# A change to a kernel

A Trainium2 kernel in raw Bass. Each change is traced through the code before it is run; then its result is given, and at the end why.

## The inputs

From the reference program:

~~~python
kernel_name = 'mk_xattn_ffn_d2_seqx_r4_5bd88a'
~~~

The reference program's inputs, by name, type and shape:

~~~text
x: float32 [4, 1024, 256]
ctx_768: float32 [4, 64, 192]
L0_xattn_w_q: float32 [256, 1024]
L0_xattn_w_kv: float32 [192, 2048]
L0_xattn_w_out: float32 [1024, 256]
L0_xattn_b_out: float32 [256]
L0_ffn_w_gate: float32 [768, 256]
L0_ffn_w_up: float32 [768, 256]
L0_ffn_w_down: float32 [256, 768]
L1_xattn_Wq: float32 [256, 1024]
L1_xattn_Wk: float32 [192, 1024]
L1_xattn_Wv: float32 [192, 1024]
L1_xattn_Wo: float32 [1024, 256]
L1_xattn_bo: float32 [256]
L1_xattn_q_down: float32 [256, 32]
L1_xattn_q_up: float32 [32, 1024]
L1_xattn_q_alpha: float32 [1]
L1_xattn_k_down: float32 [192, 32]
L1_xattn_k_up: float32 [32, 1024]
L1_xattn_k_alpha: float32 [1]
L1_xattn_v_down: float32 [192, 32]
L1_xattn_v_up: float32 [32, 1024]
L1_xattn_v_alpha: float32 [1]
L1_xattn_o_down: float32 [1024, 32]
L1_xattn_o_up: float32 [32, 256]
L1_xattn_o_alpha: float32 [1]
L1_xattn_Wk_ipa: float32 [192, 1024]
L1_xattn_Wv_ipa: float32 [192, 1024]
L1_ffn_Wr: float32 [256, 8]
L1_ffn_br: float32 [8]
L1_ffn_W1: float32 [8, 256, 1024]
L1_ffn_b1: float32 [8, 1024]
L1_ffn_W2: float32 [8, 1024, 256]
L1_ffn_b2: float32 [8, 256]
~~~

## The kernel

This version passes the check below. Parts that the changes do not touch are left out, as marked.

~~~python
from contextlib import ExitStack
import concourse.bass as bass
from concourse import mybir
F32 = mybir.dt.float32
I16 = mybir.dt.int16
I32 = mybir.dt.int32
U16 = mybir.dt.uint16
U32 = mybir.dt.uint32
F16 = mybir.dt.float16
ALU = mybir.AluOpType
ACT = mybir.ActivationFunctionType
AX = mybir.AxisListType
RMAX = bass.bass_isa.ReduceOp.max
P = 128
B, S, D = 4, 1024, 256
T = B * S
NT = T // P
# ... lines 18 to 25 left out
FF, QB = 768, 32
# ... lines 27 to 30 left out
HT = HID // P
WN = D * HID // P
TR = 2 * P
CAP = T + TR
ROW = D + 4
# ... lines 36 to 51 left out
    def sb(self, name, shape, dt=F32):
        return self.ctx.enter_context(self.nc.sbuf_tensor(f"{self.tag}_{name}", shape, dt))
    def ps(self, name, shape, dt=F32):
        return self.ctx.enter_context(self.nc.psum_tensor(f"{self.tag}_{name}", shape, dt))
    def sem(self, name):
        sem = self.kept.enter_context(self.nc.semaphore(f"{self.tag}_{name}"))
        self.taken.append(sem)
        return sem
    def block(self):
        return self.ctx.enter_context(self.nc.Block())
def need(eng, sem, n):
    if not (isinstance(n, int) and n <= 0):
        eng.wait_ge(sem, n)
# ... lines 65 to 74 left out
def prepare_first(nc, tag, w, ctx_in, ctxT, ident, M, VW, unscale, x, x_res, stats, x_in, place):
    RING = 6
    OWN, KEYS = 2 + NP // 2, 2 * NP
    with Scope(nc, tag) as s:
# ... lines 79 to 97 left out
        def _(sp):
# ... lines 99 to 104 left out
            for g, sem in enumerate(x_in):
                sp.dma_start(x_res[:, PER * g:PER * g + PER, :],
# ... lines 107 to 109 left out
        def _(pool):
            nc.gpsimd.memset(ident[:, :], 0.0).then_inc(idz, 1)
            pool.wait_ge(idz, 1)
            nc.gpsimd.affine_select(out=ident[:, :], in_=ident[:, :], compare_op=ALU.not_equal, fill=1.0,
# ... lines 114 to 119 left out
        def _(pe):
# ... lines 121 to 131 left out
            for r in range(2):
                b = bank()
                nc.tensor.transpose(ring[:, b, 0:P], crow[:, r, 0:P], ident[:, :])
                nc.tensor.transpose(ring[0:C1, b, P:2 * P], crow[:, r, P:C], ident[:, :]).then_inc(made, 1)
            pe.wait_ge(q_in, 16)
            for g in range(NP // 2):
                b = bank()
                for i in range(2):
                    for t in range(2):
                        last = nc.tensor.transpose(ring[:, b, i * D + t * P:i * D + (t + 1) * P],
                                                   wq[:, t, (2 * g + i) * P:(2 * g + i + 1) * P], ident[:, :])
# ... lines 143 to 188 left out
        def _(dve):
            def statistics(t):
                if t % PER == 0:
                    dve.wait_ge(x_in[t // PER], 16)
                nc.vector.bn_stats(stats[:, t, :], x_res[:, t, :])
# ... lines 194 to 243 left out
def prepare_folded(nc, tag, fold, ident, M, VW, unscale, stats, mv, rstd, nmr):
# ... lines 245 to 247 left out
    with Scope(nc, tag) as s:
# ... lines 249 to 272 left out
        def _(pe):
# ... lines 274 to 281 left out
            for t in range(DT):
                last = nc.tensor.transpose(ring[0:RANK, b, t * P:(t + 1) * P], down[:, t, :], ident[:, :])
            last.then_inc(made, 1)
            for g in range(2):
                b = bank()
                for t in range(4):
                    last = nc.tensor.transpose(ring[0:RANK, b, t * P:(t + 1) * P], odown[:, 4 * g + t, :], ident[:, :])
                last.then_inc(made, 1)
            pe.wait_ge(moved, 1)
            for g in range(GB):
                b = bank()
                for i in range(2):
                    at = slice((2 * g + i) * P, (2 * g + i + 1) * P)
                    for t in range(DT):
                        part = ring[:, b, i * D + t * P:i * D + (t + 1) * P]
                        nc.tensor.matmul(part, wq[:, t, at], ident[:, :], start=True, stop=False)
# ... lines 298 to 322 left out
        def _(dve):
# ... lines 324 to 361 left out
            nc.vector.scalar_tensor_tensor(out=nmr[:, :], in0=mv[:, :, 0], scalar=-1.0, in1=rstd[:, :],
# ... lines 363 to 436 left out
def rstd_of(nc, tag, stats, mv, rstd, nmr=None):
    with Scope(nc, tag) as s:
# ... lines 439 to 442 left out
        def _(dve):
# ... lines 444 to 450 left out
            if nmr is not None:
                dve.wait_ge(c, 1)
                nc.vector.scalar_tensor_tensor(out=nmr[:, :], in0=mv[:, :, 0], scalar=-1.0, in1=rstd[:, :],
# ... lines 454 to 466 left out
def attention(nc, tag, groups, bias_in, x_res, mv, rstd, nmr, stats, ident, M, VW, unscale, experts_w=None, ssq=None, w1=None, totals=None,
# ... lines 468 to 471 left out
    with Scope(nc, tag) as s:
# ... lines 473 to 479 left out
        bias = s.sb("bias", [P, D])
# ... lines 481 to 494 left out
        if quant:
            NB = FF * D // (P * QB)
            qw = quant["w"]
            bam, bsc, brs = (s.sb(n, [P, 3, NB]) for n in ("bam", "bsc", "brs"))
# ... lines 499 to 503 left out
        def tile(buf, t):
            return buf[:, bass.ds(t, 1), :].rearrange("p o d -> p (o d)")
# ... lines 506 to 508 left out
        def _(sp):
            sp.dma_start(bias[:, :], bias_in.unsqueeze(0).to_broadcast([P, D])).then_inc(bias_s, 16)
# ... lines 511 to 514 left out
            def load_half(m, e, h):
# ... lines 516 to 518 left out
                sp.dma_start(half[b][:, :].rearrange("p (t n) -> p t n", n=src.shape[2]),
                             src[bass.ds(e, 1), h * rows:(h + 1) * rows, :].rearrange("o (t p) n -> p (o t) n", p=P)
# ... lines 521 to 540 left out
        def _(pe):
# ... lines 542 to 546 left out
            def turn_x(t, j):
# ... lines 548 to 550 left out
                for d in range(DT):
                    last = nc.tensor.transpose(ps_xT[:, d * P:(d + 1) * P], xn[:, j, d * P:(d + 1) * P], ident[:, :])
                last.then_inc(xT_r, 1)
            def scores(t, j):
# ... lines 555 to 560 left out
                for c in range(2):
                    for n, (d, (a, b)) in enumerate((d, p) for d in range(DT) for p in parts):
                        last = nc.tensor.matmul(ps_s[j][:, c * CH:(c + 1) * CH], a[:, d, :],
                                                b[:, d, bass.ds(off + c * CH, CH)],
                                                start=(n == 0), stop=(n == 3 * DT - 1))
                last.then_inc(sc_r, 1)
            def turn_probs(t, j):
                pe.wait_ge(prob_r, t + 1)
                for g in range(2):
                    need(pe, phi_r, 2 * (t - 1) + g + 1)
                    need(pe, plo_r, 2 * (t - 1) + g + 1)
                    for n in range(4 * g, 4 * g + 4):
                        last = nc.tensor.transpose(ps_p[:, n, :], sc[j][:, 2 * n:2 * n + 2, :], ident[:, :])
                    last.then_inc(pT_r, 1)
            def output(t, j):
# ... lines 576 to 580 left out
                for n in range(NP):
                    for i, (a, b) in enumerate(((pT_hi, v[0]), (pT_hi, v[1]), (pT_lo, v[0]))):
                        last = nc.tensor.matmul(ps_y[:, 0:D], a[j][:, n, :], b[:, bass.ds(off + n * D, D)],
# ... lines 584 to 600 left out
        def _(act):
            def norm(t, j):
                need(act, xT_r, t - 1)
                nc.scalar.activation(xn[:, j, :], tile(x_res, t), ACT.Identity, bias=nmr[:, bass.ds(t, 1)],
                                     scale=rstd[:, bass.ds(t, 1)]).then_inc(xn_r, 1)
# ... lines 606 to 621 left out
            def squares(e, m, h):
# ... lines 623 to 628 left out
                out = part[:, :] if m else w1[0][:, bass.ds(e, 1), h * (WN // 2):(h + 1) * (WN // 2)].rearrange("p a n -> p (a n)")
                nc.scalar.activation(out, part[:, :], ACT.Square, accum_out=ssq[:, bass.ds(2 * m * E + 2 * e + h, 1)]
                                     ).then_inc(ssq_r, 1)
            def high_w(e, h):
                act.wait_ge(scale_r, e + 1)
                nc.scalar.activation(w1[0][:, bass.ds(e, 1), h * (WN // 2):(h + 1) * (WN // 2)].rearrange("p a n -> p (a n)"),
# ... lines 635 to 663 left out
        def _(dve):
# ... lines 665 to 687 left out
            def residual(t):
                dve.wait_ge(y_r, t + 1)
                dve.wait_ge(xb_r, t + 1)
                nc.vector.scalar_tensor_tensor(out=tile(x_res, t), in0=ps_y[:, 0:D], scalar=unscale[:, 1:2],
                                               in1=tile(x_res, t), op0=ALU.mult, op1=ALU.add).then_inc(res_r, 1)
            def statistics(t):
                dve.wait_ge(res_r, t + 1)
                nc.vector.bn_stats(tile(stats, t), tile(x_res, t))
            def scale_of(e):
                dve.wait_ge(ssq_r, 4 * e + 3)
                nc.vector.tensor_tensor(bm[:, :], ssq[:, bass.ds(2 * e, 1)], ssq[:, bass.ds(2 * e + 1, 1)],
                                        ALU.add).then_inc(bm_r, 1)
            def total(e):
# ... lines 701 to 703 left out
                nc.vector.tensor_scalar(totals[:, bass.ds(e, 1)], ps_xT[:, D:D + 1], 1e-30, None, ALU.max).then_inc(chain, 1)
            def scale_a(e):
                dve.wait_ge(whi_r, 2 * e + 1)
                dve.wait_ge(chain, 3 * e + 1)
                nc.vector.tensor_scalar(scale1[:, :].bitcast(I32), totals[:, bass.ds(e, 1)].bitcast(I32), 24, 23,
# ... lines 709 to 715 left out
            def low_w(g, h):
                e = g - 1
                dve.wait_ge(whi_r, 2 * g + h)
                part = [w[:, bass.ds(e, 1), h * (WN // 2):(h + 1) * (WN // 2)].rearrange("p a n -> p (a n)") for w in w1]
                nc.vector.scalar_tensor_tensor(out=part[1], in0=half[h][:, :], scalar=scale1[:, 0:1], in1=part[0],
                                               op0=ALU.mult, op1=ALU.subtract).then_inc(wlo_r, 1)
            def levels(i, part):
                half = slice(part % 2 * NB // 2, (part % 2 + 1) * NB // 2)
                wi, am, sc, rs = qw[i][:, half, :], bam[:, i, half], bsc[:, i, half], brs[:, i, half]
                per = [P, NB // 2, QB]
# ... lines 726 to 793 left out
        def _(pool):
# ... lines 795 to 805 left out
            def add_bias(t):
                pool.wait_ge(xn_r, t + 1)
                nc.gpsimd.tensor_tensor(tile(x_res, t), tile(x_res, t), bias[:, :], ALU.add).then_inc(xb_r, 1)
# ... lines 809 to 822 left out
def quantise_input(nc, x_res, stats, mv, rstd, nmr, scale_x, inv, xT, ident, w, up, WgT, WuT, WdT):
    TC = CH // P
    NM = 9
    with Scope(nc, "qx") as s:
# ... lines 827 to 843 left out
        def _(act):
            def high(m):
                i, (hi, lo) = parts(m)
                act.wait_ge(made, m + 1)
                nc.scalar.activation(hi, banked(m), ACT.Copy, scale=up[:, i:i + 1]).then_inc(high_r, 1)
            def norm(g):
                need(act, t_r, g - 1)
                need(act, am_r, g - 1)
                for i in range(TC):
                    t = TC * g + i
                    last = nc.scalar.activation(xn[g % 2][:, i, :], x_res[:, t, :], ACT.Identity,
                                                bias=nmr[:, t:t + 1], scale=rstd[:, t:t + 1])
                last.then_inc(xn_r, 1)
            high(0)
            high(1)
            act.wait_ge(ve_r, 1)
            nc.scalar.activation(sd[:, :], ve[:, :], ACT.Sqrt).then_inc(sd_r, 1)
            high(2)
            act.wait_ge(nmr_r, 1)
            for g in range(NC):
                norm(g)
                if g + 3 < NM:
                    high(g + 3)
            for m in range(NC + 3, NM):
                high(m)
        @block.tensor
        def _(pe):
            def turn_w(m):
# ... lines 872 to 874 left out
                for a in range(2):
                    for b in range(2):
# ... lines 877 to 880 left out
                        last = nc.tensor.transpose(ring[:, m % 4, (2 * a + b) * P:(2 * a + b + 1) * P], blk, ident[:, :])
                last.then_inc(made, 1)
            def turn_x(g):
                pe.wait_ge(xn_r, g + 1)
                need(pe, e_r, g - 1)
                for d in range(DT):
                    for i in range(TC):
                        last = nc.tensor.transpose(ps[g % 2][:, d, i * P:(i + 1) * P],
                                                   xn[g % 2][:, i, d * P:(d + 1) * P], ident[:, :])
# ... lines 890 to 897 left out
        def _(dve):
# ... lines 899 to 920 left out
            nc.vector.scalar_tensor_tensor(out=nmr[:, :], in0=mv[:, :, 0], scalar=-1.0, in1=rstd[:, :],
# ... lines 922 to 940 left out
def gated_mlp(nc, x_res, stats, scale_x, inv, xT, xq, WgT, WuT, WdT, un, up_dram, gate, fold, l1, ctxT, room, used):
# ... lines 942 to 944 left out
    with Scope(nc, "gm") as s:
# ... lines 946 to 980 left out
        with Scope(nc, "gu") as z:
# ... lines 982 to 993 left out
            def _(pe):
                def half(w, h, c0, mm):
                    for o in range(h * HF, h * HF + HF):
                        n = 0
                        for d in range(DT):
                            for a, b in ((w[0], xq[0]), (w[1], xq[0]), (w[0], xq[1])):
                                last = nc.tensor.matmul(ps[:, o, :], a[:, d, o * P:(o + 1) * P], b[:, d, bass.ds(c0, CH)],
# ... lines 1001 to 1247 left out
                dve.wait_ge(gall, 1)
                nc.vector.tensor_scalar(sc[:, 6:7], sc[:, SU:SU + 1], sc[:, SP:SP + 1], None, ALU.mult).then_inc(c, 1)
                dve.wait_ge(c, 1)
                nc.vector.tensor_scalar(sc[:, 7:8], allr[:, 0:1], sc[:, 6:7], 1.0 / QACT, ALU.mult, ALU.mult).then_inc(c, 1)
                dve.wait_ge(c, 2)
                nc.vector.tensor_scalar(sc[:, 7:8], sc[:, 7:8], 1e-12, None, ALU.max).then_inc(c, 1)
                dve.wait_ge(c, 3)
                nc.vector.reciprocal(sc[:, IG:IG + 1], sc[:, 7:8]).then_inc(c, 1)
                dve.wait_ge(c, 4)
                nc.vector.tensor_scalar(sc[:, IG:IG + 1], sc[:, IG:IG + 1], sc[:, 6:7], None, ALU.mult)
                nc.vector.tensor_scalar(sc[:, 7:8], sc[:, 7:8], un[:, 2:3], None, ALU.mult)
            @block.gpsimd
            def _(pool):
                pool.wait_ge(gred, 1)
                nc.gpsimd.partition_all_reduce(allr[:, 0:1], red[:, 0:1], P, RMAX).then_inc(gall, 1)
        with Scope(nc, "gd") as z:
            lv_r, ohi_r, olo_r, mm, ev = (z.sem(n) for n in ("lv_r", "ohi_r", "olo_r", "mm", "ev"))
            lv = [x[:, :].bitcast(I16) for x in stg]
            hi = [xq[0][:, j, 0:FT * CH] for j in range(2)]
            lo = [xq[1][:, j, 0:FT * CH] for j in range(2)]
            block = z.block()
            TC = CH // P
            @block.gpsimd
            def _(pool):
                pool.wait_ge(lv_r, 4)
                nc.gpsimd.memset(fold["Kd"], 0.0).then_inc(fold["clear"], 1)
            @block.sync
            def _(sp):
                done = 0
                for dst, src, end in fold["in_order"]:
                    if -(-end // (FT * CH)) > done:
                        done = -(-end // (FT * CH))
                        sp.wait_ge(lv_r, done)
                    sp.dma_start(dst, src).then_inc(fold["in"], 16)
            @block.scalar
            def _(act):
                def whole(k):
                    need(act, olo_r, k - 1)
                    nc.scalar.activation(lv[k % 2], gate[:, k * FT * CH:(k + 1) * FT * CH], ACT.Copy,
                                         scale=sc[:, IG:IG + 1]).then_inc(lv_r, 1)
                def high(k):
                    act.wait_ge(lv_r, k + 1)
                    need(act, mm, TC * (k - 1))
                    nc.scalar.copy(hi[k % 2], lv[k % 2]).then_inc(ohi_r, 1)
                whole(0)
                for k in range(NC):
                    if k + 1 < NC:
                        whole(k + 1)
                    high(k)
            @block.vector
            def _(dve):
                def rest(k):
                    dve.wait_ge(ohi_r, k + 1)
                    nc.vector.tensor_tensor(lo[k % 2], lv[k % 2], hi[k % 2], ALU.subtract).then_inc(olo_r, 1)
                def residual(t):
                    dve.wait_ge(mm, t + 1)
                    nc.vector.scalar_tensor_tensor(out=x_res[:, t, :], in0=ps[:, t % TC, 0:D], scalar=sc[:, 7:8],
                                                   in1=x_res[:, t, :], op0=ALU.mult, op1=ALU.add).then_inc(ev, 1)
                def statistics(t):
                    dve.wait_ge(ev, t + 1)
                    nc.vector.bn_stats(stats[:, t, :], x_res[:, t, :])
                rest(0)
                for k in range(NC):
                    if k + 1 < NC:
                        rest(k + 1)
                    for t in range(TC * k, TC * k + TC):
                        residual(t)
                        if t:
                            statistics(t - 1)
                statistics(NT - 1)
            @block.tensor
            def _(pe):
                for k in range(NC):
                    pe.wait_ge(olo_r, k + 1)
                    for i in range(TC):
                        need(pe, ev, TC * (k - 1) + i + 1)
                        for o in range(FT):
                            at = slice(o * CH + i * P, o * CH + (i + 1) * P)
                            for n, (a, b) in enumerate(((hi, WdT[0]), (hi, WdT[1]), (lo, WdT[0]))):
                                last = nc.tensor.matmul(ps[:, i, 0:D], a[k % 2][:, at], b[:, o, :],
# ... lines 1328 to 1340 stand in the diff
        idx = s.sb("idx", [P, TK, 8], U32)
        idf = s.sb("idf", [P, TK, 2])
        oh = s.sb("oh", [P, 2, TK, E])
        ind, tot, incl = s.sb("ind", [P, TK, E]), s.sb("tot", [P, TK, E]), s.sb("incl", [P, TK, E])
        run = s.sb("run", [P, E])
        ones = s.sb("ones", [P, P])
# ... lines 1347 to 1353 stand in the diff
        bm, bmr = s.sb("bm", [P, 2, E]), s.sb("bmr", [P, 2, E])
        wpow = s.sb("wpow", [P, 2, E])
        wsc = s.sb("wsc", [P, 2, E])
        hp, hs = s.sb("hp", [P, E]), s.sb("hs", [P, E])
        pad = s.sb("pad", [P, ROW])
        ntf, nti, jump = s.sb("ntf", [P, E]), s.sb("nti", [P, E], I32), s.sb("jump", [P, E])
        cum = s.sb("cum", [P, E])
        tid = s.sb("tid", [P, NTL])
        ge = s.sb("ge", [P, NTL, E])
        tf = s.sb("tf", [P, 2, NTL])
        cnt = s.sb("cnt", [P, E], I32)
        ps_t = [s.ps(f"ps_t{j}", [P, CH]) for j in range(2)]
        ps_r = [s.ps(f"ps_r{j}", [P, CH]) for j in range(2)]
        ps_c = [s.ps(f"ps_c{j}", [P, CH]) for j in range(2)]
        (cst, xn_r, t_r, xt_r, sc_mm, sc_r, c, e_r, d_r, b1_t, b1_c, ind_r, rank_mm, cnt_r, padded,
# ... lines 1369 to 1375 stand in the diff
        CONSTS = 10
# ... lines 1377 to 1382 stand in the diff
                src = w["L1_ffn_W2"]
                rows = src.shape[1] // 2
                need(sp, wlo_r, q - NS + 1)
                sp.dma_start(stage[q % NS][:, :].rearrange("p (t n) -> p t n", n=src.shape[2]),
                             src[q // 2, (q % 2) * rows:(q % 2 + 1) * rows, :].rearrange("(t p) n -> p t n", p=P)
                             ).then_inc(half_in[q % NS], 16)
            for q in range(NS):
                load_half(q)
            for g in range(B):
                sp.dma_start(acc[g * S:(g + 1) * S, :].rearrange("(p t) d -> p t d", p=P),
                             x_res[:, g * NT // B:(g + 1) * NT // B, :]).then_inc(acc_in, 16)
            for q in range(NS, 2 * E):
                load_half(q)
            sp.wait_ge(cst, CONSTS)
            for q in range(TR // P):
                sp.dma_start(xs[E * CAP + q * P:E * CAP + (q + 1) * P, :], pad[:, :]).then_inc(padded, 16)
            sp.wait_ge(cnt_r, 1)
            for e in range(E):
                n = nc.sync.value_load(cnt[0:1, e:e + 1], min_val=0, max_val=T)
                for q in range(TR // P):
                    sp.dma_start(xs[bass.ds(n + (e * CAP + q * P), P), :], pad[:, :]).then_inc(padded, 16)
            sp.wait_ge(padded, 16 * (E + 1) * (TR // P))
            sp.wait_ge(acc_in, 16 * 4)
        @block.gpsimd
        def _(pool):
            g = nc.gpsimd
            g.iota(eid[:, :], pattern=[[1, E]], base=0, channel_multiplier=0,
                   allow_small_or_imprecise_dtypes=True).then_inc(cst, 1)
            g.iota(base[:, :], pattern=[[CAP, E]], base=0, channel_multiplier=0,
                   allow_small_or_imprecise_dtypes=True).then_inc(cst, 1)
            g.iota(tid[:, :], pattern=[[1, NTL]], base=0, channel_multiplier=0,
                   allow_small_or_imprecise_dtypes=True).then_inc(cst, 1)
            g.iota(tok[:, :].bitcast(I32), pattern=[[S, B], [1, NT // B]], base=0, channel_multiplier=NT // B).then_inc(cst, 1)
            g.memset(ones[:, :], 1.0).then_inc(cst, 1)
            g.memset(pad[:, 0:ROW - 1], 0.0).then_inc(cst, 1)
            g.iota(pad[:, ROW - 1:ROW].bitcast(I32), pattern=[[0, 1]], base=T, channel_multiplier=1).then_inc(cst, 1)
            g.memset(tri[:, :], 1.0).then_inc(cst, 1)
            pool.wait_ge(cst, 8)
            g.affine_select(out=tri[:, :], in_=tri[:, :], compare_op=ALU.is_gt, fill=0.0, base=0,
                            pattern=[[1, P]], channel_multiplier=-1).then_inc(cst, 1)
            g.memset(run[:, :], 0.0).then_inc(cst, 1)
            pool.wait_ge(bm_r, 1)
            g.partition_all_reduce(bmr[:, :, :], bm[:, :, :], P, RMAX).then_inc(bmr_r, 1)
            last_row = g.to_reg(E * CAP - 1)
            for t in range(NT):
# ... lines 1428 to 1438 stand in the diff
            nc.tensor.transpose(ps_c[0][:, 0:E * HT], b1r[:, :], ident[0:E * HT, 0:E * HT]).then_inc(b1_t, 1)
            def turn(t):
                pe.wait_ge(xn_r, t + 1)
# ... lines 1442 to 1448 stand in the diff
                pe.wait_ge(xt_r, t + 1)
                if i == 0:
                    need(pe, sc_r, c - 1)
                for d in range(DT):
                    last = nc.tensor.matmul(ps_r[c % 2][:, i * E:(i + 1) * E], xt[t % 2][:, d, :], wr[:, d, :],
                                            start=(d == 0), stop=(d == DT - 1))
                last.then_inc(sc_mm, 1)
            def rank(c):
                pe.wait_ge(ind_r, c + 1)
                if c == 0:
                    pe.wait_ge(cst, CONSTS)
                    pe.wait_ge(b1_c, 1)
                nc.tensor.matmul(ps_c[0][:, 0:TK * E], tri[:, :], ind[:, :, :], start=True, stop=True).then_inc(rank_mm, 1)
                nc.tensor.matmul(ps_c[1][:, 0:TK * E], ones[:, :], ind[:, :, :], start=True, stop=True).then_inc(rank_mm, 1)
            for t in range(NT):
                turn(t)
                if t:
                    score(t - 1)
                if t % TK == 2 and t > TK:
                    rank(t // TK - 1)
            score(NT - 1)
            rank(NK - 1)
        @block.scalar
# ... lines 1472 to 1479 stand in the diff
                need(act, sc_mm, t - 1)
                nc.scalar.copy(xt[t % 2][:, :, :], ps_t[t % 2][:, 0:D].rearrange("p (d n) -> p d n", d=DT)).then_inc(xt_r, 1)
            def high(q):
                act.wait_ge(half_in[q % NS], 16 * (q // NS + 1))
                nc.scalar.activation(half_of(0, q), stage[q % NS][:, :], ACT.Copy,
                                     scale=wsc[:, 1, q // 2:q // 2 + 1]).then_inc(whi_r, 1)
            def ratio(c):
                act.wait_ge(d_r, c + 1)
                nc.scalar.activation(wt[:, 1, :], wt[:, 0, :], ACT.Exp).then_inc(e_r, 1)
            norm(0)
            for t in range(NT):
                if t + 1 < NT:
                    norm(t + 1)
                copy(t)
# ... lines 1494 to 1503 stand in the diff
            v = nc.vector
            dve.wait_ge(r_in, 48)
            dve.wait_ge(b1_t, 1)
            v.tensor_copy(b1T[:, :], ps_c[0][:, 0:E * HT]).then_inc(b1_c, 1)
            dve.wait_ge(b1_c, 1)
            halves = ssq[:, 2 * E:4 * E].rearrange("p (e h) -> p e h", h=2)
            v.tensor_tensor(bm[:, 0, :], halves[:, :, 0], halves[:, :, 1], ALU.add)
            v.tensor_reduce(bm[:, 1, :], b1T[:, :].rearrange("p (e t) -> p e t", e=E), AX.X, ALU.max,
                            apply_absolute_value=True).then_inc(bm_r, 1)
            n = [0]
            def then(ins):
                n[0] += 1
                ins.then_inc(c, 1)
                dve.wait_ge(c, n[0])
            dve.wait_ge(bmr_r, 1)
            then(v.tensor_scalar(bm[:, 0, :], bmr[:, 0, :], 1e-30, None, ALU.max))
            v.tensor_scalar(wpow[:, 0, :].bitcast(I32), sums[:, :].bitcast(I32), 24, 23,
                            ALU.logical_shift_right, ALU.logical_shift_left)
            then(v.tensor_scalar(wpow[:, 1, :].bitcast(I32), bm[:, 0, :].bitcast(I32), 24, 23,
                                 ALU.logical_shift_right, ALU.logical_shift_left))
            then(v.reciprocal(wsc[:, :, :], wpow[:, :, :]))
            v.tensor_scalar(wsc[:, :, :], wsc[:, :, :], 2.0 ** (14 - 64), None, ALU.mult).then_inc(wsc_r, 1)
            def inner_scales():
                then(v.tensor_scalar(hp[:, :], wpow[:, 0, :], 2.0 ** 65 * D, None, ALU.mult))
                then(v.tensor_tensor(hp[:, :], hp[:, :], bmr[:, 1, :], ALU.add))
                then(v.tensor_scalar(hp[:, :].bitcast(I32), hp[:, :].bitcast(I32), EXPONENT, None, ALU.bitwise_and))
                then(v.reciprocal(hs[:, :], hp[:, :]))
                then(v.tensor_scalar(hs[:, :], hs[:, :], 2.0 ** 14, None, ALU.mult))
                v.tensor_tensor(b1T[:, :].rearrange("p (e t) -> p e t", e=E), b1T[:, :].rearrange("p (e t) -> p e t", e=E),
                                hs[:, :].unsqueeze(2).to_broadcast([P, E, HT]), ALU.mult)
                then(v.tensor_scalar(unscale[:, 0, :], wpow[:, 0, :], 2.0 ** (64 - 14) / XN_SCALE, None, ALU.mult))
                v.tensor_tensor(unscale[:, 0, :], unscale[:, 0, :], hs[:, :], ALU.mult)
                then(v.tensor_scalar(unscale[:, 1, :], wpow[:, 1, :], 2.0 ** (64 - 14), None, ALU.mult))
                then(v.tensor_scalar(hp[:, :], hp[:, :], 2.0 ** -14, None, ALU.mult))
                v.tensor_tensor(unscale[:, 1, :], unscale[:, 1, :], hp[:, :], ALU.mult)
            def low(q):
                dve.wait_ge(whi_r, q + 1)
                v.scalar_tensor_tensor(out=half_of(1, q), in0=stage[q % NS][:, :], scalar=wsc[:, 1, q // 2:q // 2 + 1],
                                       in1=half_of(0, q), op0=ALU.mult, op1=ALU.subtract).then_inc(wlo_r, 1)
            k = [0]
            def link_on(ins):
                k[0] += 1
                ins.then_inc(link, 1)
                dve.wait_ge(link, k[0])
            def choose(c):
                dve.wait_ge(sc_mm, TK * (c + 1))
                v.tensor_tensor(scores[:, :, :], ps_r[c % 2][:, 0:TK * E].rearrange("p (t e) -> p t e", e=E),
                                brb[:, :].unsqueeze(1).to_broadcast([P, TK, E]), ALU.add).then_inc(sc_r, 1)
                dve.wait_ge(sc_r, c + 1)
                for i in range(TK):
                    last = v.max(out=top[:, i, :], in_=scores[:, i, :])
                link_on(last)
                v.tensor_tensor(wt[:, 0, :], top[:, :, 1], top[:, :, 0], ALU.subtract).then_inc(d_r, 1)
                for i in range(TK):
                    last = v.max_index(out=idx[:, i, :], in_max=top[:, i, :], in_values=scores[:, i, :])
                link_on(last)
                link_on(v.tensor_copy(idf[:, :, :], idx[:, :, 0:2]))
                if c == 0:
                    dve.wait_ge(cst, CONSTS)
                for n in range(2):
                    last = v.tensor_tensor(oh[:, n, :, :], idf[:, :, n].unsqueeze(2).to_broadcast([P, TK, E]),
                                           eid[:, :].unsqueeze(1).to_broadcast([P, TK, E]), ALU.is_equal)
# ... lines 1566 to 1574 stand in the diff
                link_on(v.tensor_tensor(out[:, :, D + 2], wt[:, 1, :], wt[:, 2, :], ALU.mult))
                v.tensor_tensor(out[:, :, D + 1], wt[:, 2, :], out[:, :, D + 2], ALU.subtract)
                v.tensor_copy(out[:, :, D], idf[:, :, 0])
                v.tensor_copy(out[:, :, D + 3].bitcast(U32), tok[:, TK * c:TK * c + TK])
                dve.wait_ge(rank_mm, 2 * (c + 1))
                link_on(v.tensor_copy(tot[:, :, :], ps_c[1][:, 0:TK * E].rearrange("p (t e) -> p t e", e=E)))
                for e in range(E):
                    last = v.tensor_tensor_scan(incl[:, :, e], ones[:, 0:TK], tot[:, :, e], run[:, e:e + 1],
                                                ALU.mult, ALU.add)
                link_on(last)
                v.tensor_copy(run[:, :], incl[:, TK - 1, :])
                link_on(v.tensor_tensor(tot[:, :, :], incl[:, :, :], tot[:, :, :], ALU.subtract))
                link_on(v.tensor_tensor(tot[:, :, :], ps_c[0][:, 0:TK * E].rearrange("p (t e) -> p t e", e=E), tot[:, :, :],
                                        ALU.add))
                link_on(v.tensor_tensor(tot[:, :, :], tot[:, :, :], base[:, :].unsqueeze(1).to_broadcast([P, TK, E]), ALU.add))
                for n in range(2):
                    last = v.tensor_tensor(oh[:, n, :, :], oh[:, n, :, :], tot[:, :, :], ALU.mult)
                link_on(last)
# ... lines 1593 to 1599 stand in the diff
            for m in range(NK):
                choose(m)
                place(m)
# ... lines 1603 to 1609 stand in the diff
            then(v.tensor_scalar(nti[:, :], nti[:, :], 8, None, ALU.logical_shift_right))
            then(v.tensor_copy(ntf[:, :], nti[:, :]))
            then(v.tensor_tensor_scan(cum[:, :], ones[:, 0:E], ntf[:, :], 0.0, ALU.mult, ALU.add))
            v.tensor_scalar(jump[:, :], ntf[:, :], -1.0, float(CAP // TR), ALU.mult, ALU.add)
            then(v.tensor_tensor(ge[:, :, :], tid[:, :].unsqueeze(2).to_broadcast([P, NTL, E]),
                                 cum[:, :].unsqueeze(1).to_broadcast([P, NTL, E]), ALU.is_ge))
            then(v.tensor_reduce(tf[:, 1, :], ge[:, :, :], AX.X, ALU.add))
            then(v.tensor_tensor(ge[:, :, :], ge[:, :, :], jump[:, :].unsqueeze(1).to_broadcast([P, NTL, E]), ALU.mult))
            then(v.tensor_reduce(tf[:, 0, :], ge[:, :, :], AX.X, ALU.add))
# ... lines 1619 to 1625 stand in the diff
        row = [s.sb(f"row{j}", [P, Q, ROW]) for j in range(2)]
        meta = [s.sb(f"meta{j}", [P, Q, 4]) for j in range(2)]
        first = s.sb("first", [P, Q, 1])
        mt = [s.sb(f"mt{j}", [P, Q, 2]) for j in range(2)]
        xT_hi, xT_lo = ([s.sb(f"xT_{n}{j}", [P, DT, TR], F16) for j in range(2)] for n in ("hi", "lo"))
        hT = s.sb("hT", [P, HT, TR])
        hT_hi, hT_lo = ([s.sb(f"hT_{n}{j}", [P, HT, TR], F16) for j in range(2)] for n in ("hi", "lo"))
        yb = s.sb("yb", [P, Q, D])
        yo = [s.sb(f"yo{j}", [P, Q, D]) for j in range(2)]
        b2s = x_res[:, 0:E, :]
        ps_t = s.ps("ps_t", [P, DT, TR])
        ps_h = s.ps("ps_h", [P, HT, TR])
        ps_y = [s.ps(f"ps_y{j}", [P, Q, D]) for j in range(2)]
        b2_in, t_r, xhi_r, xlo_r, h_mm, hf_r, hhi_r, hlo_r, y_mm, meta_r, mt_r, yb_r, yo_r, added = (
            s.sem(n) for n in ("b2_in", "t_r", "xhi_r", "xlo_r", "h_mm", "hf_r", "hhi_r", "hlo_r",
                               "y_mm", "meta_r", "mt_r", "yb_r", "yo_r", "added"))
        row_in = [s.sem(f"row_in{j}") for j in range(2)]
        begun, turned, first_r = s.sem("begun"), s.sem("turned"), s.sem("first_r")
        block = s.block()
        def look_up(eng, what, i, top):
            return eng.value_load(table[0:1, what, bass.ds(i, 1)], min_val=0, max_val=top)
        def in_pairs(eng, lead, lag, step):
            odd = NTL % 2
            for k in range(-lead, 4 + odd):
                step(k, k % 2)
            with eng.Fori(2, NTL // 2 - 2, 1) as i:
                for j in range(2):
                    step(2 * i + (j + odd), (j + odd) % 2)
            for k in range(NTL - 4, NTL + lag):
                step(k, k % 2)
        @block.sync
        def _(sp):
            def load(i, j):
                r = look_up(nc.sync, 0, i, E * CAP // TR)
                need(sp, t_r, i - 1)
                need(sp, meta_r, i - 1)
                sp.dma_start(row[j][:, :, :], xs[bass.ds(r * TR, TR), :].rearrange("(q p) d -> p q d", p=P)
                             ).then_inc(row_in[j], 16)
            def step(k, j):
                if there(k + 3, NTL):
                    load(k + 3, (j + 1) % 2)
            load(0, 0)
            sp.dma_start(b2s, b2.unsqueeze(0).to_broadcast([P, E, D])).then_inc(b2_in, 16)
            in_pairs(nc.sync, 2, 0, step)
        @block.tensor
        def _(pe):
            def turn_x(i, j):
                pe.wait_ge(row_in[j], 16 * (i // 2 + 1))
                need(pe, xlo_r, i)
                for d in range(DT):
                    for q in range(Q):
                        last = nc.tensor.transpose(ps_t[:, d, q * P:(q + 1) * P], row[j][:, q, d * P:(d + 1) * P], ident[:, :])
                last.then_inc(t_r, 1)
            def up(i, j):
                e = look_up(nc.tensor, 1, i, E - 1)
                pe.wait_ge(xhi_r, i + 1)
                pe.wait_ge(xlo_r, i + 1)
                whi, wlo = (x[:, :, :].rearrange("p e n -> p (e n)") for x in w1)
                for g in range(2):
                    need(pe, hf_r, 2 * (i - 1) + g + 1)
                    for n in range(4 * g, 4 * g + 4):
                        m = 0
                        for d in range(DT):
                            for a, b in ((whi, xT_hi[j]), (whi, xT_lo[j]), (wlo, xT_hi[j])):
                                last = nc.tensor.matmul(ps_h[:, n, :], a[:, bass.ds(e * WN + d * HID + n * P, P)], b[:, d, :],
                                                        start=(m == 0), stop=(m == 3 * DT - 1))
                                m += 1
                    last.then_inc(h_mm, 1)
            def down(i, j):
                e = look_up(nc.tensor, 1, i, E - 1)
                pe.wait_ge(hlo_r, 2 * i + 2)
                need(pe, yb_r, i - 1)
                whi, wlo = (x[:, :, :].rearrange("p e n -> p (e n)") for x in w2)
                for q in range(Q):
                    for n in range(HT):
                        for m, (a, b) in enumerate(((hT_hi[j], whi), (hT_hi[j], wlo), (hT_lo[j], whi))):
                            last = nc.tensor.matmul(ps_y[j][:, q, :], a[:, n, q * P:(q + 1) * P],
                                                    b[:, bass.ds(e * WN + n * D, D)],
                                                    start=(n == 0 and m == 0), stop=(n == HT - 1 and m == 2))
                last.then_inc(y_mm, 1)
# ... lines 1706 to 1714 left out
        def _(act):
# ... lines 1716 to 1719 left out
            def relu(i, j):
                e = look_up(nc.scalar, 1, i, E - 1)
                for g in range(2):
# ... lines 1723 to 1725 left out
                    for n in range(4 * g, 4 * g + 4):
                        last = nc.scalar.activation(hT[:, n, :], ps_h[:, n, :], ACT.Relu,
                                                    bias=b1T[:, bass.ds(e * HT + n, 1)], scale=unscale[:, 0, bass.ds(e, 1)])
# ... lines 1729 to 1736 left out
        def _(dve):
            def take_meta(i, j):
                dve.wait_ge(row_in[j], 16 * (i // 2 + 1))
                need(dve, mt_r, i - 1)
                nc.vector.tensor_copy(meta[j][:, :, :], row[j][:, :, D:ROW]).then_inc(meta_r, 1)
            def keep_meta(i, j):
                e = look_up(nc.vector, 1, i, E - 1)
                need(dve, added, 16 * Q * (i - 1))
                dve.wait_ge(meta_r, i + 1)
                need(dve, mt_r, i)
                nc.vector.scalar_tensor_tensor(out=first[:, :, :], in0=meta[j][:, :, 0:1], scalar=eid[:, bass.ds(e, 1)],
# ... lines 1748 to 1764 left out
            def weigh(i, j):
# ... lines 1766 to 1770 left out
                nc.vector.scalar_tensor_tensor(out=yb[:, :, :], in0=ps_y[j][:, :, :], scalar=unscale[:, 1, bass.ds(e, 1)],
                                               in1=b2s[:, bass.ds(e, 1), :].to_broadcast([P, Q, D]),
# ... lines 1773 to 1789 left out
        def _(pool):
            last_row = nc.gpsimd.to_reg(T - 1)
            def add(i, j):
                pool.wait_ge(yo_r, i + 1)
                for q in range(Q):
                    need(pool, added, 16 * (Q * i + q))
                    pool.sem_inc(begun, 1)
                    nc.gpsimd.indirect_dma_start(out=acc[:, :],
                                                 out_offset=bass.IndirectOffsetOnAxis(ap=mt[j][:, q, 1:2].bitcast(U32), axis=0),
                                                 in_=yo[j][:, q, :], in_offset=None, bounds_check=last_row, oob_is_err=False,
# ... lines 1800 to 1802 left out
def program(nc, w, out):
    with ExitStack() as always, ExitStack() as first, ExitStack() as second, Scope(nc, "main") as s:
        Scope.kept = always
        x_res = s.sb("x_res", [P, NT, D])
        mv, rstd = s.sb("mv", [P, NT, 2]), s.sb("rstd", [P, NT])
        nmr = s.sb("nmr", [P, NT])
        stats = s.sb("stats", [P, NT, 6])
        ident = s.sb("ident", [P, P])
# ... lines 1811 to 1819 left out
        def cross(layer, weights, groups, bias, M, arena=None, quant=None, fold=None, w1=None, sums=None, used=(), ahead=None):
            with Scope(nc, f"c{layer}") as z:
                VW = [z.sb(f"VW{i}", [P, B, NP, D], F16) for i in range(2)]
                unscale = z.sb("unscale", [P, 2])
                if layer == 0:
                    prepare_first(nc, "pa0", weights, w["ctx_768"], ctxT, ident, M, VW, unscale, w["x"], x_res, stats, x_in,
                                  arena[:, 3 * FF * D // P:3 * FF * D // P + 10 * INNER])
                    rstd_of(nc, "r0", stats, mv, rstd, nmr)
                else:
                    prepare_folded(nc, "pa1", fold, ident, M, VW, unscale, stats, mv, rstd, nmr)
                attention(nc, f"at{layer}", groups, bias, x_res, mv, rstd, nmr, stats, ident, M, VW, unscale,
                          (w["L1_ffn_W1"], w["L1_ffn_W2"]) if layer else None, ssq, w1, sums, quant, used, ahead)
        with Scope(nc, "a") as a:
# ... lines 1833 to 1849 left out
            with Scope(nc, "f") as z:
# ... lines 1851 to 1857 left out
                quantise_input(nc, x_res, stats, mv, rstd, nmr, scale_x, inv, xT, ident, wq8, up, WgT, WuT, WdT)
                up_dram = nc.dram_tensor("up_scratch", (2 * NC, P, FT // 2 * CH), F32, kind="Internal").ap()
                gated_mlp(nc, x_res, stats, scale_x, inv, xT, xq, WgT, WuT, WdT, un, up_dram, gate, fold, l1, ctxT, room, used)
# ... lines 1861 to 1864 left out
            with Scope(nc, "e") as z:
# ... lines 1866 to 1878 left out
                xs = nc.dram_tensor("xs", (E * CAP + TR, ROW), F32, kind="Internal").ap()
                acc = out.rearrange("b s d -> (b s) d")
                rstd_of(nc, "r4", stats, mv, rstd, nmr)
                route(nc, w, router, b1T, eid, x_res, rstd, nmr, ident, w2, ssq, sums, unscale, xs, acc, table)
                experts(nc, w["L1_ffn_b2"], b1T, eid, x_res, w1, w2, unscale, ident, xs, acc, table)
# ... lines 1884 to 1897 left out
~~~

## The check

Each version is built for the chip and then run in the instruction-level simulator with its race detector on. The run must end, and the outputs must be finite and agree with the reference within bounds. A version can fail by a data race, a semaphore race, a deadlock, NaN or inf, wrong values, a read of memory that it has not written, or a refusal by the build. The simulator fills memory that was never written with NaN and refuses most reads of bytes that still belong to an earlier tile.

## Change 1, to the kernel above

~~~diff
--- before.py
+++ after.py
@@ -1328,13 +1328,14 @@
                                                         start=(o == 0 and n == 0), stop=(o == FT - 1 and n == 2))
                         last.then_inc(mm, 1)
 def route(nc, w, router, b1T, eid, x_res, rstd, nmr, ident, w2, ssq, sums, unscale, xs, acc, table):
-    TK = 8
+    TK = 4
+    NB = 4
     NK = NT // TK
     NS = 4
-    HIGHS = ((), (1, 3, 5, 7), (0, 1, 3, 4, 6, 7), (0, 1, 3, 4, 6, 7))
+    HIGHS = ((),) + 5 * ((1, 3),) + 2 * ((0, 1, 3),)
     with Scope(nc, "rt") as s:
         wr, brb, b1r, r_in = (router[n] for n in ("wr", "brb", "b1r", "in"))
-        pay = [s.sb(f"pay{j}", [P, TK, ROW]) for j in range(2)]
+        pay = [s.sb(f"pay{j}", [P, TK, ROW]) for j in range(NB)]
         xt = [s.sb(f"xt{j}", [P, DT, P]) for j in range(2)]
         scores = s.sb("scores", [P, TK, E])
         top = s.sb("top", [P, TK, 8])
@@ -1347,7 +1348,7 @@
         tri = s.sb("tri", [P, P])
         wt = s.sb("wt", [P, 3, TK])
         posf = s.sb("posf", [P, TK, 2])
-        pos = [s.sb(f"pos{j}", [P, TK, 2], U32) for j in range(2)]
+        pos = [s.sb(f"pos{j}", [P, TK, 2], U32) for j in range(NB)]
         tok = s.sb("tok", [P, NT], U32)
         base = s.sb("base", [P, E])
         stage = [s.sb(f"stage{j}", [P, WN // 2]) for j in range(NS)]
@@ -1369,7 +1370,7 @@
          meta_r, acc_in) = (s.sem(n) for n in (
             "cst", "xn_r", "t_r", "xt_r", "sc_mm", "sc_r", "c", "e_r", "d_r", "b1_t", "b1_c", "ind_r",
             "rank_mm", "cnt_r", "padded", "meta_r", "acc_in"))
-        sent = [s.sem(f"sent{j}") for j in range(2 * TK)]
+        sent = [s.sem(f"sent{j}") for j in range(NB * TK)]
         half_in = [s.sem(f"half_in{j}") for j in range(NS)]
         wsc_r, whi_r, wlo_r, bm_r, bmr_r, link = (
             s.sem(n) for n in ("wsc_r", "whi_r", "wlo_r", "bm_r", "bmr_r", "link"))
@@ -1377,6 +1378,8 @@
         block = s.block()
         def half_of(part, q):
             return w2[part][:, q // 2, (q % 2) * (WN // 2):(q % 2 + 1) * (WN // 2)]
+        def highs_to(c):
+            return sum(len(h) for h in HIGHS[:c])
         @block.sync
         def _(sp):
             def load_half(q):
@@ -1428,11 +1431,11 @@
                 c, i = divmod(t, TK)
                 pool.wait_ge(meta_r, c + 1)
                 for k in range(2):
-                    g.indirect_dma_start(out=xs[:, :], out_offset=bass.IndirectOffsetOnAxis(ap=pos[c % 2][:, i, k:k + 1], axis=0),
-                                         in_=pay[c % 2][:, i, :], in_offset=None, bounds_check=last_row,
-                                         oob_is_err=True).then_inc(sent[t % (2 * TK)], 16)
-            for j in range(2 * TK):
-                pool.wait_ge(sent[j], 32 * NT // (2 * TK))
+                    g.indirect_dma_start(out=xs[:, :], out_offset=bass.IndirectOffsetOnAxis(ap=pos[c % NB][:, i, k:k + 1], axis=0),
+                                         in_=pay[c % NB][:, i, :], in_offset=None, bounds_check=last_row,
+                                         oob_is_err=True).then_inc(sent[t % (NB * TK)], 16)
+            for j in range(NB * TK):
+                pool.wait_ge(sent[j], 32 * len(range(j, NT, NB * TK)))
         @block.tensor
         def _(pe):
             pe.wait_ge(r_in, 48)
@@ -1442,7 +1445,7 @@
                 need(pe, xt_r, t - 1)
                 for d in range(DT):
                     last = nc.tensor.transpose(ps_t[t % 2][:, d * P:(d + 1) * P],
-                                               pay[t // TK % 2][:, t % TK, d * P:(d + 1) * P], ident[:, :])
+                                               pay[t // TK % NB][:, t % TK, d * P:(d + 1) * P], ident[:, :])
                 last.then_inc(t_r, 1)
             def score(t):
                 c, i = divmod(t, TK)
@@ -1472,8 +1475,8 @@
         def _(act):
             def norm(t):
                 c, i = divmod(t, TK)
-                need(act, sent[t % (2 * TK)], 32 * (c // 2))
-                nc.scalar.activation(pay[c % 2][:, i, 0:D], x_res[:, t, :], ACT.Identity, bias=nmr[:, t:t + 1],
+                need(act, sent[t % (NB * TK)], 32 * (c // NB))
+                nc.scalar.activation(pay[c % NB][:, i, 0:D], x_res[:, t, :], ACT.Identity, bias=nmr[:, t:t + 1],
                                      scale=rstd[:, t:t + 1]).then_inc(xn_r, 1)
             def copy(t):
                 act.wait_ge(t_r, t + 1)
@@ -1494,10 +1497,10 @@
                 c, i = divmod(t, TK)
                 if t == TK:
                     act.wait_ge(wsc_r, 1)
-                if i in HIGHS[c]:
-                    high(sum(len(h) for h in HIGHS[:c]) + HIGHS[c].index(i))
                 if t % TK == 1 and t > TK:
                     ratio(t // TK - 1)
+                if i in HIGHS[c]:
+                    high(highs_to(c) + HIGHS[c].index(i))
             ratio(NK - 1)
         @block.vector
         def _(dve):
@@ -1566,9 +1569,9 @@
                 link_on(last)
                 v.tensor_tensor(ind[:, :, :], oh[:, 0, :, :], oh[:, 1, :, :], ALU.add).then_inc(ind_r, 1)
             def place(c):
-                out = pay[c % 2]
+                out = pay[c % NB]
                 for i in range(TK):
-                    need(dve, sent[c % 2 * TK + i], 32 * (c // 2))
+                    need(dve, sent[c % NB * TK + i], 32 * (c // NB))
                 dve.wait_ge(e_r, c + 1)
                 link_on(v.tensor_scalar(wt[:, 0, :], wt[:, 1, :], 1.0, None, ALU.add))
                 link_on(v.reciprocal(wt[:, 2, :], wt[:, 0, :]))
@@ -1593,7 +1596,7 @@
                 for n in range(2):
                     last = v.tensor_reduce(posf[:, :, n], oh[:, n, :, :], AX.X, ALU.add)
                 link_on(last)
-                v.tensor_copy(pos[c % 2][:, :, :], posf[:, :, :]).then_inc(meta_r, 1)
+                v.tensor_copy(pos[c % NB][:, :, :], posf[:, :, :]).then_inc(meta_r, 1)
             def lows(a, b):
                 for q in range(a, b):
                     low(q)
@@ -1603,7 +1606,7 @@
                 if m == 0:
                     inner_scales()
                 if m < NK - 1:
-                    lows(4 * m, 4 * m + 4)
+                    lows(highs_to(m), highs_to(m + 1))
             then(v.tensor_copy(cnt[:, :], run[:, :]))
             dve.sem_inc(cnt_r, 1)
             then(v.tensor_scalar(nti[:, :], run[:, :], float(TR - 1), None, ALU.add))
@@ -1619,7 +1622,7 @@
             then(v.tensor_tensor(tf[:, 0, :], tf[:, 0, :], tid[:, :], ALU.add))
             v.tensor_scalar(table[:, 0, :], tf[:, 0, :], float(E * CAP // TR), None, ALU.min)
             v.tensor_scalar(table[:, 1, :], tf[:, 1, :], float(E - 1), None, ALU.min)
-            lows(12, 16)
+            lows(highs_to(NK - 1), highs_to(NK))
 def experts(nc, b2, b1T, eid, x_res, w1, w2, unscale, ident, xs, acc, table):
     Q = TR // P
     with Scope(nc, "ex") as s:
~~~

### Trace

1. The diff in order.
   - Constants: TK 8→4, new NB=4, so NK is 32/4=8. HIGHS becomes eight tuples.
   - `pay` and `pos` get NB buffers instead of 2.
   - `sent` has NB*TK semaphores.
   - `highs_to(c)` is a new helper.
   - Pool: scatters index `pos[c % NB]`, `pay[c % NB]`, `sent[t % (NB * TK)]`, and the final wait count is rewritten.
   - PE: `turn` reads `pay[t // TK % NB]`.
   - ACT: `norm` has new buffer and wait; `ratio` moves before `high`.
   - DVE: `place` has new slot and waits, `pos[c % NB]`; `lows` ranges use `highs_to`, and so does the last `lows`.

2. Sizes. `pay` was 2*8*260*4 = 16640 bytes per partition and is now 4*4*260*4 = 16640. `pos` was 2*8*2*4 = 128 and stays 128. The `[P, TK, ...]` tiles shrink. `sent` was 16 semaphores and is 16. No growth of space or semaphores. `v.max` still sees E=8 values per row (16 halves is 2*E), so its operand is unchanged. The local `NB` in `attention` is another function's name.

3. HIGHS totals. 0 + 5*2 + 2*3 = 16 = 2*E. `highs_to` gives 0,0,2,4,6,8,10,13,16 for c=0..8. `high(highs_to(c) + index)` yields q=0..15 in rising order, and `whi_r` rises once per q. DVE runs lows(0,0), (0,2), (2,4), (4,6), (6,8), (8,10), (10,13) for m=0..6, then (13,16). Every half is handled exactly once, in order.

4. Are slots and semaphores consistent? Scatter uses t%16; `place` uses c%4*4+i, which is (4c+i)%16, the same. For c=0..3 both waits are 0 and skipped; for c=4..7 they are 32. The scatters of tile t add 16 twice, so 32 means both landed, as the Trainium skill's DMA page requires of a full count. Final wait: len(range(j,32,16))=2, so 64, equal to four scatters of 16. Balanced.

5. Can second-round increments meet a first-round wait? Scatter t=16 waits `meta_r` 5, from place(4). place(4) waits `sent[0..3]` at 32, and norm(16)'s wait at 32 precedes `xn_r` 17, turn, copy, score, choose(4), and so place(4). So both waits are satisfied before the next increments. Closed by that chain.

6. Is any `pay` slot overwritten early? norm(16) writes pay[0][:,0] after both scatters of t=0 ended. PE's turn(0) read ended before copy(0), an earlier ACT instruction that waited `t_r`. DVE writes columns D..D+3 and `pos[0]` for chunk 4 only after all four `sent` waits. PE reads the slot (t//4)%4, the one norm wrote, after `xn_r` t+1. The scatter reads columns 0..D-1, whose writer is ordered through `sc_mm` and choose(c) before `meta_r`. Bytes and names agree.

7. Single-buffered tiles with more chunks.
   - `wt[:,1]`: ratio(c+1) waits `d_r` c+2, raised in choose(c+1), after place(c)'s linked reads. `wt[:,0]`: choose(c+1) comes after place(c) waited `e_r` c+1.
   - `ind`: rewritten in choose(c+1), while place(c) waited `rank_mm` 2(c+1).
   - `ps_c`: rank(c+1) waits `ind_r` c+2, issued after place(c)'s `link_on` reads of both banks.
   - `ps_r[c%2]`: the first score of chunk c waits `sc_r` c-1, so choose(c-2) has read it. Transitions are at 32 columns, inside one bank.

8. Do PE, ACT and DVE form a cycle at ordinary chunks? PE rank(c) runs at t=4c+6, ratio(c) at t=4c+5. For c=0: ratio(0) at t=5 needs choose(0), which needs `sc_mm` 4, from score(3) at PE t=4. norm(4), norm(5), and copy(3) precede it. rank(0) at PE t=6 needs turn(6); norm(6) was issued in ACT trip 5 before ratio(0). score(5) needs copy(5), also before ratio(0). place(0) can finish. No loop.

9. Do the new `lows` at chunk m block? At m=1, lows(0,2) waits high(1) at ACT t=7. ACT needs stage loads 0 and 1, which are unconditional, and ratio(0) at t=5, already served. High(4) at t=13 needs load 4, hence `wlo_r` 1, from m=1. place(1) needs ratio(1) at t=9 and rank(1) at PE t=10, both earlier. High(6) and high(7), at t=17 and 19, need `wlo_r` 3 and 4, given at m=2. Middle trip: high(8), t=21, needs `wlo_r` 5 from m=3, whose ratio(3) was at t=17.

10. The three-high chunks are tighter. High(10), high(11) at t=24, 25 need `wlo_r` 7, 8, from m=4; ratio(4) was at t=21. High(12) at t=27 needs `wlo_r` 9, from m=5: place(5) needs ratio(5) at t=25 and rank(5) at PE t=26, served by norm(26) and copy(25) in ACT trip 25. High(13), t=28, needs 10, also m=5.

11. Does high(14) at t=29 hang? It needs `wlo_r` 11, low(10), at m=6 after place(6). place(6) needs `e_r` 7, from ratio(6) at t=29, and the moved `ratio` now comes before the high. It also needs rank(6) at PE t=30: turn(30) needs norm(30), issued in trip 29; its wait is `sent[14]` 32, from chunk 3. score(29) needs copy(29), also before high(14). So low(10) runs; its own wait `whi_r` 11 was met at t=24. High(15) at t=31 needs 12, low(11), likewise. With the old order this would have been a cycle; the moved line closes it.

12. SP queue: load 15 needs `wlo_r` 12, given at m=6, before the `cnt_r` wait that follows on SP. `cnt_r` comes after place(7), which needs only ratio(7), at ACT's end after high(15). The final lows(13,16) need no later event. Stage slot reuse waits for low(q-4), which itself waited for high(q-4), so both readers are done.

13. Values: `run` carries across chunks via `incl[:, TK-1, :]`, written before linked instructions, so ranks over eight chunks of four equal those over four of eight. `tok[:, TK*c:TK*c+TK]` covers 0..31. With lows(0,0) at m=0, choose(1) follows inner_scales directly; it reads none of `hp`, `b1T` or `unscale`.

14. Weighing: slots, counts, totals and waits all balance. The riskiest new point is high(14) at t=29 waiting on place(6), closed by `ratio(t // TK - 1)` ahead of `high`. The forecast is that the version passes.

Verdict before the run: it passes the check (chance of passing: 92 in 100).

### Result

The version passed the check.

## Why change 1 passed

A near version deadlocked:

~~~text
DeadlockException: Deadlock detected!
simulate(): machine quiescent with 20 timeline(s) still parked — deadlock:
  core 0 I-8031: parked on SemWait { wait: SyncWait { sync_type: semaphore, id: 213, ant_name: Some("rt_wlo_r"), wait_mode: sem_ge_imm, wait_value: Some(11), wait_reg: None }, receive_overhead_ns: 0 }
  core 0 I-8312: parked on SemWait { wait: SyncWait { sync_type: semaphore, id: 128, ant_name: Some("rt_meta_r"), wait_mode: sem_ge_imm, wait_value: Some(7), wait_reg: None }, receive_overhead_ns: 8 }
[cut]
~~~

From that version to this one:

~~~diff
--- before.py
+++ after.py
@@ -1498,8 +1498,8 @@
                 if t == TK:
                     act.wait_ge(wsc_r, 1)
+                if t % TK == 1 and t > TK:
+                    ratio(t // TK - 1)
                 if i in HIGHS[c]:
                     high(highs_to(c) + HIGHS[c].index(i))
-                if t % TK == 1 and t > TK:
-                    ratio(t // TK - 1)
             ratio(NK - 1)
         @block.vector
~~~

The schedule is tightest at t=29 in the scalar loop. There `high(14)` waits for stage load 14, and SP issues that load only after `need(sp, wlo_r, q - NS + 1)`, which is `wlo_r` 11. The eleventh increment is `low(10)`, which `lows(highs_to(m), highs_to(m + 1))` places at m=6, after `place(6)`. `place(6)` waits `e_r` 7, which `ratio(6)` raises in the same scalar trip. Since `ratio(t // TK - 1)` now stands before `high(...)`, that increment comes first. Another input, `rank(6)` at PE trip 30, needs `norm(30)` and `copy(29)`, both issued earlier in trip 29.

The near version had the two calls the other way round. Its message shows one instruction parked on `rt_wlo_r` at 11, which fits SP's load 14, and one on `rt_meta_r` at 7, which fits Pool waiting for `place(6)`. That closes the loop: high, load, low, place, ratio, behind high on the in-order scalar queue. The scalar instruction itself is not in the printed part of the message, so its place in the loop comes from the code. The deciding rule also comes from the code: a wait must not need an increment queued behind it on the same engine.

On a chip. No chip run of this version is shown, and a pass in the simulator leaves that open.

The trace in hindsight. The forecast was right. Step 11 decided it: it derived `wlo_r` 11, `place(6)` and `e_r` 7, and predicted the cycle under the old order, which the near version's message bears out. One clause is too strong: step 12 says that `place(7)` needs only `ratio(7)`, but it also waits for `rank_mm` 16 from `rank(7)` and for `sent[12]` to `sent[15]` at 32. Neither wait depends on anything queued behind it, so the conclusion stands. The recount gives the same values: `highs_to` 0, 0, 2, 4, 6, 8, 10, 13, 16; high(14) at t=29; ratio(6) at t=29; rank(6) at PE trip 30; 64 on each `sent`. Steps 4 to 6 on `sent` and the four `pay` slots agree with the clean race-detector run. The pass also settles the waits of high(12), high(13) and high(15) in steps 10 and 11. E=8 in step 2 was inferred, since its definition is left out.

To carry over. When a change to chunk size redistributes staged loads among chunks, find for each load the increment that frees its buffer. Then check, for the densest chunks, that nothing needed to reach that increment is queued behind the load's consumer on the same engine.
